# A change to a kernel

A Trainium2 kernel in raw Bass. Each change is traced through the code before it is run; then its result is given, and at the end why.

## The inputs

From the reference program:

~~~python
kernel_name = 'mk_xattn_seq_d1_seqx_r2_d6ad87'
~~~

The reference program's inputs, by name, type and shape:

~~~text
x: float32 [4, 2048, 640]
ctx_2048: float32 [4, 77, 1024]
fside_S_0: float32 [2048]
L0_xattn_W_q: float32 [640, 640]
L0_xattn_W_k: float32 [1024, 640]
L0_xattn_W_v: float32 [1024, 640]
L0_xattn_W_k_ip: float32 [1024, 640]
L0_xattn_W_v_ip: float32 [1024, 640]
L0_xattn_W_out: float32 [640, 640]
L0_xattn_b_out: float32 [640]
~~~

## The kernel

This version passes the check below. Parts that the changes do not touch are left out, as marked.

~~~python
from contextlib import ExitStack
import concourse.bass as bass
from concourse import mybir
F32 = mybir.dt.float32
F32R = mybir.dt.float32r
F16 = mybir.dt.float16
I32 = mybir.dt.int32
ALU = mybir.AluOpType
ACT = mybir.ActivationFunctionType
AX = mybir.AxisListType
RMAX = bass.bass_isa.ReduceOp.max
HEADS = 20
N_IP = 4
SEM_SCALE = 0.5
EPS = 1e-12
HG = 4
SUB = 4
TILE = 512
# ... lines 19 to 23 left out
def xattn_kernel(nc, x, ctx_in, mask, W_q, W_k, W_v, W_kip, W_vip, W_out, b_out, out):
    B, S, C = x.shape
    T_ALL, E = ctx_in.shape[1:]
    T = T_ALL - N_IP
    DH = C // HEADS
    P = 128
    CC = C // P
    EC = E // P
    NI = S // TILE
    SLOTS = NI * CC
    GK = HG * T_ALL
    XW = T + N_IP + 1 + DH
    COL_G, COL_ONE, COL_V = T, T + N_IP, T + N_IP + 1
    SPLIT = P - T
    IPR = HEADS * N_IP
    HALF = C // 2
    SCALE = float(DH) ** -0.5
    kt_d = nc.dram_tensor("kt_d", (B, CC, 2, P, T_ALL), F32, kind="Internal").ap()
    x_d = nc.dram_tensor("x_d", (B, 2, P, HEADS, XW), F16, kind="Internal").ap()
    vw_d = nc.dram_tensor("vw_d", (B, IPR + 1, 2, C), F32, kind="Internal").ap()
    top = ExitStack()
    with top:
        def tensors(stack):
            def sb(name, shape, dt):
                return stack.enter_context(nc.sbuf_tensor(name, shape, dt))
            return sb
        sb = tensors(top)
        def psum(name, dt=F32, cols=512):
            return top.enter_context(nc.psum_tensor(name, [P, cols], dt))
        def sem(name):
            return top.enter_context(nc.semaphore(name))
        ps_S = [psum("ps_S0"), psum("ps_S1")]
        ps_U = [psum("ps_U0"), psum("ps_U1")]
        ps_Q = psum("ps_Q")
        ps_M = psum("ps_M")
        ps_O = psum("ps_O")
        ps_PT = psum("ps_PT", F16, 1024)
        ident = sb("ident", [P, P], F32)
        ident16 = sb("ident16", [P, P], F16)
        wq = [sb("wq_hi", [P, CC, C], F32R), sb("wq_lo", [P, CC, C], F32R)]
        wo = [sb("wo_hi", [P, CC, C], F32R), sb("wo_lo", [P, CC, C], F32R)]
# ... lines 65 to 70 stand in the diff
    P, B, S, C, E, T, T_ALL, CC, EC = (g[k] for k in "P B S C E T T_ALL CC EC".split())
    XW, COL_G, COL_ONE, COL_V, IPR, HALF, DH, SPLIT = (
        g[k] for k in "XW COL_G COL_ONE COL_V IPR HALF DH SPLIT".split())
# ... lines 74 to 80 stand in the diff
    with stack:
        def sb(name, shape, dt):
            return stack.enter_context(nc.sbuf_tensor(name, shape, dt))
        def sem(name):
            return stack.enter_context(nc.semaphore(name))
        w_k = sb("w_k", [P, EC, C], F32)
        w_v = sb("w_v", [P, EC, C], F32)
        w_ip = sb("w_ip", [P, EC, C], F32)
        w_raw = sb("w_raw", [P, CC, C], F32)
# ... lines 90 to 126 stand in the diff
        with nc.Block() as block:
            @block.sync
            def _(sp):
                sp.dma_start(ctx_sb[:], ctx_in.rearrange("b t e -> t b e")).then_inc(ld_ctx, 16)
                sp.dma_start(w_k[:], g["W_k"].rearrange("(c p) n -> p c n", p=P)).then_inc(ld_wk, 16)
                sp.dma_start(w_ip[:], g["W_kip"].rearrange("(c p) n -> p c n", p=P)).then_inc(ld_wkip, 16)
                sp.dma_start(w_raw[:], g["W_q"].rearrange("(c p) n -> p c n", p=P)).then_inc(ld_wq, 16)
                sp.dma_start(w_v[:], g["W_v"].rearrange("(c p) n -> p c n", p=P)).then_inc(ld_wv, 16)
                sp.dma_start(mask_sb[:], g["mask"].rearrange("(k p) -> p k", p=P),
# ... lines 136 to 142 stand in the diff
                sp.wait_ge(k_hi, 2 * CC)
                sp.wait_ge(k_lo, 2 * CC)
# ... lines 145 to 169 stand in the diff
                nc.gpsimd.memset(ident[:], 0.0).then_inc(zeroed, 1)
                nc.gpsimd.memset(ident16[:], 0.0).then_inc(zeroed, 1)
                pool.wait_ge(zeroed, 2)
                for one in (ident, ident16):
                    nc.gpsimd.affine_select(out=one[:], in_=one[:], compare_op=ALU.not_equal, fill=1.0, base=0,
                                            pattern=[[-1, P]], channel_multiplier=1).then_inc(made_ident, 1)
                nc.gpsimd.memset(vip_bd[:], 0.0).then_inc(bd_zero, 1)
                for k in range(2):
                    pool.wait_ge(local_max, k + 1)
                    nc.gpsimd.partition_all_reduce(amax[:, 2 + k:3 + k], amax[:, k:k + 1], P, RMAX).then_inc(all_max, 1)
            @block.scalar
            def _(act):
                for b in range(B):
                    act.dma_start(ipn[b * N_IP:(b + 1) * N_IP, :], ctx_in[b, T:T_ALL, :]).then_inc(ld_ip, 16)
                for c in range(0, EC, 2):
                    act.wait_ge(tr_ready, c + 1)
                    nc.scalar.activation(ctxT[:, c].rearrange("p b t -> p (b t)"),
                                         ps_S[0][:, 0:B * T_ALL], ACT.Copy).then_inc(tr_even, 1)
                act.wait_ge(ld_ip, 16 * B)
                nc.scalar.activation(squares, ipn[:], ACT.Square, accum_out=ss[0:N16, 0:1]).then_inc(sq_ready, 1)
                for c in range(CC):
                    act.wait_ge(k_ready, c + 1)
                    psk = ps_U[c % 2]
                    nc.scalar.activation(kt[0][:, c, :, 0:T], psk[:, 0:B * T].rearrange("p (b t) -> p b t", b=B),
                                         ACT.Copy).then_inc(k_hi, 1)
                    nc.scalar.activation(kt[0][:, c, :, T:T_ALL],
                                         psk[:, B * T:B * T_ALL].rearrange("p (b n) -> p b n", b=B),
                                         ACT.Copy).then_inc(k_hi, 1)
# ... lines 198 to 236 stand in the diff
                def link(ins):
                    chain[0] += 1
                    ins.then_inc(dve, 1)
                    v.wait_ge(dve, chain[0])
                nc.vector.memset(kg16[:, :, 1, :], 0.0).then_inc(dve, 1)
                nc.vector.memset(kg16[:, :, 0, T_ALL:T_ALL + 1], 1.0).then_inc(dve, 1)
                chain[0] += 2
                link(nc.vector.memset(amax[:], 0.0))
                for c in range(1, EC, 2):
# ... lines 246 to 251 stand in the diff
                link(nc.vector.tensor_scalar(y.bitcast(I32), sq.bitcast(I32), -0.5, RSQRT_MAGIC, ALU.mult, ALU.add))
                for _ in range(4):
                    link(nc.vector.tensor_tensor(t, y, y, ALU.mult))
                    link(nc.vector.scalar_tensor_tensor(out=t, in0=t, scalar=-0.5, in1=sq, op0=ALU.mult, op1=ALU.mult))
                    link(nc.vector.scalar_tensor_tensor(out=y, in0=t, scalar=1.5, in1=y, op0=ALU.add, op1=ALU.mult))
                link(nc.vector.tensor_scalar(y, y, 1.0 / EPS, None, ALU.min))
                nc.vector.tensor_scalar(ipn[:], ipn[:], y, None, ALU.mult).then_inc(ipn_ready, 1)
                def key_lo(c):
                    v.wait_ge(k_hi, 2 * c + 2)
                    for s0, s1, t0, t1 in ((0, B * T, 0, T), (B * T, B * T_ALL, T, T_ALL)):
                        nc.vector.tensor_tensor(kt[1][:, c, :, t0:t1],
                                                ps_U[c % 2][:, s0:s1].rearrange("p (b t) -> p b t", b=B),
                                                kt[0][:, c, :, t0:t1].bitcast(F32), ALU.subtract).then_inc(k_lo, 1)
                key_lo(0)
                link(nc.vector.tensor_reduce(amax[0:T_ALL, 4:5], ctx_sb[:].rearrange("t b e -> t (b e)"), AX.X, ALU.max,
                                             apply_absolute_value=True))
                nc.vector.tensor_copy(amax[0:T_ALL, 0:1], amax[0:T_ALL, 4:5]).then_inc(local_max, 1)
                key_lo(1)
                v.wait_ge(wq_hi, 1)
                nc.vector.tensor_tensor(wq[1][:], w_raw[:], wq[0][:].bitcast(F32), ALU.subtract).then_inc(wq_lo, 1)
# ... lines 272 to 278 stand in the diff
                                             ALU.bitwise_and))
                link(nc.vector.reciprocal(ss[:, 6:7], ss[:, 4:5]))
# ... lines 281 to 288 stand in the diff
                v.wait_ge(kg_read, B)
                columns = ((0, T, ss[0:T, 8:9]), (T, T_ALL, ss[0:T, 9:10]))
                for c0, c1, sc in columns:
                    nc.vector.tensor_scalar(kg16[:, :, 0, c0:c1], kg_raw[:, :, c0:c1], sc, None,
                                            ALU.mult).then_inc(kg16_hi, 1)
                v.wait_ge(kg16_hi, 2)
                for c0, c1, sc in columns:
                    last = nc.vector.scalar_tensor_tensor(out=kg16[:, :, 1, c0:c1], in0=kg_raw[:, :, c0:c1],
                                                          scalar=sc, in1=kg16[:, :, 0, c0:c1],
# ... lines 298 to 326 stand in the diff
                link(nc.vector.tensor_scalar(ss[:, 5:6], amax[:, 3:4], 1e-30, None, ALU.max))
                link(nc.vector.tensor_scalar(ss[:, 5:6].bitcast(I32), ss[:, 5:6].bitcast(I32), 0x7F800000, None,
                                             ALU.bitwise_and))
                link(nc.vector.reciprocal(ss[:, 7:8], ss[:, 5:6]))
                nc.vector.tensor_scalar(ss[:, 10:11], ss[:, 7:8], float(2 ** 14), None, ALU.mult).then_inc(scaled, 1)
                link(nc.vector.tensor_scalar(inv_sv, ss[:, 5:6], float(2 ** -14), None, ALU.mult))
# ... lines 333 to 350 stand in the diff
                pe.wait_ge(ld_ctx, 16)
                for c in range(EC):
                    if c >= 2:
                        pe.wait_ge(tr_even if c % 2 == 0 else tr_odd, c // 2)
                    for b in range(B):
                        last = nc.tensor.transpose(ps_S[c % 2][:, b * T_ALL:(b + 1) * T_ALL],
                                                   ctx_sb[:, b, c * P:(c + 1) * P], ident[0:T_ALL, 0:T_ALL])
# ... lines 358 to 396 stand in the diff
                    if m >= 2:
                        pe.wait_ge(vt_read, m - 1)
                    for c in range(EC):
                        last = nc.tensor.matmul(ps_vt[m % 2][:, 0:B * T].rearrange("p (b t) -> p b t", b=B),
# ... lines 401 to 425 stand in the diff
    def has(self, n):
        return not (self.first and n < 0) and not (self.last and n >= 0)
    def count(self, per_batch, n):
        return self.b * per_batch + n
def main_loop(nc, top, g):
    P, B, S, C, T, T_ALL, CC = (g[k] for k in "P B S C T T_ALL CC".split())
    XW, COL_G, COL_ONE, COL_V, IPR, HALF, DH, SPLIT = (
        g[k] for k in "XW COL_G COL_ONE COL_V IPR HALF DH SPLIT".split())
    NI, SLOTS, GK, SCALE = (g[k] for k in "NI SLOTS GK SCALE".split())
    ps_S, ps_U, ps_Q, ps_M, ps_O, ps_PT = (g[k] for k in "ps_S ps_U ps_Q ps_M ps_O ps_PT".split())
    ident, ident16, wq, wo, mask_sb, inv_sv, inv_eps = (
        g[k] for k in "ident ident16 wq wo mask_sb inv_sv inv_eps".split())
    kt_d, x_d, vw_d, x, out = (g[k] for k in "kt_d x_d vw_d x out".split())
# ... lines 439 to 441 left out
    X_RING = NI
    assert NI == 4 and SLOTS % 4 == 0 and SLOTS % AT_RING == 0
    LT, LU = 2, 3
    PASSES = ((0, 0), (0, 1), (1, 0))
    STACK = (P, 2 * T - SPLIT)
    LO_B, HI, LO_A = 0, T - SPLIT, 2 * T - SPLIT
    Q_MMS = [(c, a, m) for c in range(CC) for a, m in PASSES]
    O_MMS = [(k, a, m) for k in range(CC + 1) for a, m in PASSES]
    Q_PARTS = 3
    Q_PIECE, O_PIECE = len(Q_MMS) // Q_PARTS, len(O_MMS) // 2
    def sb(name, shape, dt):
        return top.enter_context(nc.sbuf_tensor(name, shape, dt))
    def sem(name):
        return top.enter_context(nc.semaphore(name))
# ... lines 456 to 462 stand in the diff
    bias = [sb(f"bias{i}", [P, HG], F32) for i in range(2)]
    s_ip = [sb(f"s_ip{i}", [P, SUB * HG, N_IP], F32) for i in range(SIP_RING)]
    pr = [sb(f"pr{i}", [P, HG, T], F32) for i in range(P_RING)]
    ph = [sb(f"ph{i}", [P, HG, 2 * T], F16) for i in range(2)]
    pts = [sb(f"pts{i}", [P, HG, 2, P], F16) for i in range(2)]
    n2 = [sb(f"n2_{i}", [P, SUB * HG], F32) for i in range(2)]
    nd = [sb(f"nd{i}", [P, SUB * HG, N_IP + 1], F32) for i in range(2)]
    rd = [sb(f"rd{i}", [P, SUB * HG], F32) for i in range(2)]
    attn = [sb(f"attn{i}", [P, SUB, HG, DH], F32) for i in range(2)]
    aT = [[sb(f"aT{r}_{k}", [P, TILE], F32R) for k in range(2)] for r in range(AT_RING)]
    pip = sb("pip", [P, SUB, IPR + 1], F32)
    pipT = [sb(f"pipT{k}", [IPR + 1, TILE], F32R) for k in range(2)]
    NH = SUB * HG
    n2h, y, yt, rde, w_sem, fmx, se, three_halves = (
# ... lines 477 to 483 stand in the diff
    vw_loaded, cleared = sem("vw_loaded"), sem("cleared")
    xT_ready, xT_hi, xT_lo = sem("xT_ready"), sem("xT_hi_done"), sem("xT_lo_done")
    q_ready, q_hi, q_lo = sem("q_ready"), sem("q_hi_done"), sem("q_lo_done")
    s_ready, max_done, s_read, bias_ready = sem("s_ready"), sem("max_done"), sem("s_read"), sem("bias_ready")
    p_ready, ph_ready, pl_ready = sem("p_ready"), sem("ph_ready"), sem("pl_ready")
    pt_ready, pts_ready = sem("pt_ready"), sem("pts_ready")
    u_ready, nd_done, prod_done, rd_done, n2_done, attn_ready = (
        sem(n) for n in "u_ready nd_done prod_done rd_done n2_done attn_ready".split())
    aT_ready, aT_hi, aT_lo = sem("aT_ready"), sem("aT_hi_done"), sem("aT_lo_done")
    n2h_done, y0_ready, newton_step, y_ready = (sem(n) for n in "n2h_done y0_ready newton_step y_ready".split())
    rde_done, f_step, f_ready, ef_ready, se_done, rs_ready, mask_done, pip_ready = (
        sem(n) for n in "rde_done f_step f_ready ef_ready se_done rs_ready mask_done pip_ready".split())
    pT_ready, pT_hi, pT_lo = sem("pT_ready"), sem("pT_hi_done"), sem("pT_lo_done")
    o_ready, o_added = sem("o_ready"), sem("o_added")
# ... lines 498 to 501 left out
    OUT_AT = {(6, 3): (0, 0), (7, 0): (0, 1), (7, 1): (1, 0), (7, 2): (1, 1), (8, 0): (2, 0), (8, 1): (2, 1),
              (8, 2): (3, 0), (8, 3): (3, 1), (9, 0): (4, 0), (9, 2): (4, 1), (9, 3): (5, 0), (10, 0): (5, 1),
              (10, 2): (6, 0), (10, 3): (6, 1), (11, 0): (7, 0), (11, 1): (7, 1)}
    STORE_AT = {(7, 3): 0, (9, 0): 1, (10, 1): 2, (11, 2): 3}
    XT_AT = {(2, 3): (0, "M"), (3, 0): (1, "M"), (3, 1): (2, "Q"), (3, 2): (3, "M"), (3, 3): (4, "Q")}
    FIRST, LAST, TAIL = -4, SLOTS - 4, 7
# ... lines 508 to 515 stand in the diff
                todo.append(("q", slot + ahead, 0, part, "Q"))
        for back in range(3):
            if w.has(i - back) and (k + CC * back, s) in OUT_AT:
# ... lines 519 to 527 stand in the diff
    def before(slot, s):
        return (slot, s - 1) if s else (slot - 1, SUB - 1)
# ... lines 530 to 536 stand in the diff
                "out": (o_added, w.count(NI * OUTS, OUTS * i + c + 1))}[kind]
    def user_before(w, slot, s, entry):
        at = extras(w, slot, s)
        at = at[:at.index(entry)]
        for _ in range(UNITS):
# ... lines 542 to 547 left out
    def steps(w):
        for slot in range(FIRST, TAIL if w.last else LAST):
            for s in range(SUB):
                yield SUB * slot + s, slot, s
    with nc.Block() as block:
        @block.sync
        def _(sp):
            def turn(w):
                def rows(dram, i):
                    return dram[bass.ds(w.b + i // NI, 1)].rearrange("a (i s p) c -> (a i) p s c", s=SUB, p=P)[i % NI]
# ... lines 558 to 563 stand in the diff
                    if s == 0 and FIRST <= slot < FIRST + CC and not w.last:
                        kg = slot - FIRST
                        if w.first and kg == 0:
                            sp.wait_ge(cleared, 3)
                        if w.has(SUB * slot - 1):
                            sp.wait_ge(s_ready, w.count(UNITS, SUB * slot))
# ... lines 570 to 574 left out
                    if s == 0 and FIRST < slot <= FIRST + CC and not w.last:
                        kg = slot - FIRST - 1
                        if w.has(SUB * (slot - 1) - 1):
                            sp.wait_ge(u_ready, w.count(UNITS, SUB * (slot - 1)))
                        for tile, rows_used in enumerate(STACK):
                            sp.dma_start(xm[0:rows_used, tile, kg * HG:(kg + 1) * HG, :],
                                         x_d[bass.ds(w.b, 1)].rearrange("a k p h w -> (a k) p h w")
                                         [tile, 0:rows_used, kg * HG:(kg + 1) * HG, :]).then_inc(xm_loaded[kg], 16)
                    if s == 2 and slot == 6 and not w.last:
                        if w.has(-1):
                            sp.wait_ge(o_ready, w.count(NI * OUTS, 0))
                        sp.dma_start(vw[:].bitcast(F32),
                                     vw_d[bass.ds(w.b, 1)].rearrange("a r k c -> (a r) k c")).then_inc(vw_loaded, 16)
                    for back in (1, 2):
                        if w.has(i - back) and (k + CC * back, s) in STORE_AT:
                            j, q = i - back, STORE_AT[k + CC * back, s]
                            sp.wait_ge(o_added, w.count(NI * OUTS, OUTS * j + 2 * q + 2))
                            sp.dma_start(rows(out, j)[:, q], x_in[j % X_RING][:, q, :]).then_inc(x_stored[j % X_RING], 16)
# ... lines 593 to 596 left out
            for r in range(X_RING):
                sp.wait_ge(x_stored[r], 16 * SUB * B)
        @block.scalar
        def _(act):
            def turn(w):
                for t, slot, s in steps(w):
                    u = t - 1
                    if w.has(u):
# ... lines 605 to 608 left out
                        nc.scalar.activation(ph[u % 2][:, :, HI:LO_A], pr[u % P_RING][:], ACT.Copy).then_inc(ph_ready, 1)
                    for kind, i, c, _, m in finished(w, slot, s):
                        if kind == "x":
                            act.wait_ge(xT_ready, w.count(SLOTS, CC * i + c + 1))
                            if w.has(i - 1):
                                part = Q_MMS.index((c, *PASSES[-1])) // Q_PIECE
                                act.wait_ge(q_ready, w.count(Q_PARTS * SLOTS, Q_PARTS * (CC * i - 1) + part + 1))
                            nc.scalar.activation(xT[0][:, c, :], bank[m][:], ACT.Copy).then_inc(xT_hi, 1)
                        elif kind == "q":
                            act.wait_ge(q_ready, w.count(Q_PARTS * SLOTS, Q_PARTS * (i + 1)))
                            if w.has(i - 2):
                                act.wait_ge(s_ready, w.count(UNITS, SUB * (i - 1)))
                            nc.scalar.activation(qT[i % 2][0][:], ps_Q[:], ACT.Copy).then_inc(q_hi, 1)
                        elif kind == "attn":
# ... lines 623 to 625 left out
                            nc.scalar.activation(aT[i % AT_RING][0][:], ps_M[:], ACT.Copy, scale=inv_sv).then_inc(aT_hi, 1)
                        elif kind == "ip":
# ... lines 628 to 630 left out
                            nc.scalar.activation(pipT[0][:], ps_M[0:IPR + 1, :], ACT.Copy).then_inc(pT_hi, 1)
# ... lines 632 to 638 left out
                    if w.has(u):
# ... lines 640 to 642 left out
                        nc.scalar.activation(pts[u % 2][:].rearrange("t h k p -> t (h k p)"), ps_PT[:],
                                             ACT.Copy).then_inc(pts_ready, 1)
# ... lines 645 to 658 left out
        def _(pool):
# ... lines 660 to 664 left out
            LINKS = 4 * NEWTON - 1
            def turn(w):
                for t, slot, s in steps(w):
                    u = t - 1
                    if w.has(u):
# ... lines 670 to 672 left out
                        for col, t0, t1 in ((LO_A, 0, SPLIT), (LO_B, SPLIT, T)):
                            nc.gpsimd.tensor_tensor(ph[u % 2][:, :, col:col + t1 - t0], pr[u % P_RING][:, :, t0:t1],
                                                    ph[u % 2][:, :, HI + t0:HI + t1], ALU.subtract).then_inc(pl_ready, 1)
                    n = slot - 1
                    if s == 3 and w.has(n):
                        pool.wait_ge(y0_ready, w.count(SLOTS, n + 1))
                        link = LINKS * n
                        for it in range(NEWTON):
                            nc.gpsimd.tensor_tensor(yt[:], y[:], y[:], ALU.mult).then_inc(newton_step, 1)
                            pool.wait_ge(newton_step, w.count(LINKS * SLOTS, link + 1))
                            nc.gpsimd.tensor_tensor(yt[:], yt[:], n2h[:], ALU.mult).then_inc(newton_step, 1)
                            pool.wait_ge(newton_step, w.count(LINKS * SLOTS, link + 2))
                            nc.gpsimd.tensor_tensor(yt[:], three_halves[:], yt[:], ALU.subtract).then_inc(newton_step, 1)
                            pool.wait_ge(newton_step, w.count(LINKS * SLOTS, link + 3))
                            step = nc.gpsimd.tensor_tensor(y[:], y[:], yt[:], ALU.mult)
                            if it < NEWTON - 1:
                                step.then_inc(newton_step, 1)
                                pool.wait_ge(newton_step, w.count(LINKS * SLOTS, link + 4))
# ... lines 691 to 715 left out
        def _(v):
            def lo_part(dst, src, hi, hi_done, n, signal):
                v.wait_ge(hi_done, n)
                nc.vector.tensor_tensor(dst, src, hi.bitcast(F32), ALU.subtract).then_inc(signal, 1)
            def turn(w):
                def f_link(n, k):
                    v.wait_ge(f_step, w.count(4 * SLOTS, 4 * n + k))
                for t, slot, s in steps(w):
                    for kind, i, c, _, m in finished(w, slot, s):
                        if kind == "out":
                            v.wait_ge(o_ready, w.count(NI * OUTS, OUTS * i + c + 1))
                            half = x_in[i % X_RING][:, c // 2, (c % 2) * HALF:(c % 2 + 1) * HALF]
                            nc.vector.tensor_tensor(half, bank[m][:, 0:HALF], half, ALU.add).then_inc(o_added, 1)
# ... lines 729 to 826 left out
        def _(pe):
            def turn(w):
                for t, slot, s in steps(w):
# ... lines 830 to 868 left out
                    for entry in extras(w, slot, s):
                        kind, i, c, part, m = entry
# ... lines 871 to 903 left out
                        elif kind == "out":
                            q, h = divmod(c, 2)
                            cols = slice(h * HALF, (h + 1) * HALF)
# ... lines 907 to 927 left out
def kernel(**inputs):
# ... lines 929 to 934 left out
    for name in _INS:
        a = _np.ascontiguousarray(inputs[name])
        arrays[f"in_{name}_dram"] = a
        args.append(nc.dram_tensor(f"in_{name}_dram", a.shape, _mybir.dt.from_np(a.dtype), kind="ExternalInput").ap())
    args.append(nc.dram_tensor("out_0_dram", inputs["x"].shape, _mybir.dt.float32, kind="ExternalOutput").ap())
# ... lines 940 to 942 left out
~~~

## The check

Each version is built for the chip and then run in the instruction-level simulator with its race detector on. The run must end, and the outputs must be finite and agree with the reference within bounds. A version can fail by a data race, a semaphore race, a deadlock, NaN or inf, wrong values, a read of memory that it has not written, or a refusal by the build. The simulator fills memory that was never written with NaN and refuses most reads of bytes that still belong to an earlier tile. The race detector takes semaphore waits and drains, with what follows from them, as order. Queue order serves between TensorE's matmuls and transposes, except in the row-tile case below; on another engine it does not order a compute instruction's write after an earlier compute instruction's read, whatever the distance. It also counts as data races, when nothing orders them, two engines on one PSUM bank and 32-partition quadrant, reads included; two matmuls from different row tiles of one tiling mode into one bank and quadrant; and two Pool instructions in which different Q7 cores both read or both write the same 16 partitions, the cores being counted from each operand's start partition. A wait on an engine's compute instruction covers its earlier compute instructions. Most reads of SBUF or PSUM bytes last written under another tensor's name are refused, padding included.

## Change 1, to the kernel above

~~~diff
--- before.py
+++ after.py
@@ -65,6 +65,8 @@
         mask_sb = sb("mask_sb", [P, S // P], F32)
         inv = sb("inv", [P, 2], F32)
         inv_sv, inv_eps = inv[:, 0:1], inv[:, 1:2]
+        x_in0 = sb("x_in0", [P, SUB, C], F32)
+        x_loaded0 = sem("x_loaded0")
         prologue(nc, top, locals())
         main_loop(nc, top, locals())
 def prologue(nc, top, g):
@@ -74,7 +76,7 @@
     ps_S, ps_U, ps_Q, ps_M, ps_O = (g[k] for k in "ps_S ps_U ps_Q ps_M ps_O".split())
     ident, ident16, wq, wo, mask_sb, inv_sv, inv_eps = (
         g[k] for k in "ident ident16 wq wo mask_sb inv_sv inv_eps".split())
-    kt_d, x_d, vw_d, ctx_in = g["kt_d"], g["x_d"], g["vw_d"], g["ctx_in"]
+    kt_d, x_d, vw_d, ctx_in, x_in0, x_loaded0 = (g[k] for k in "kt_d x_d vw_d ctx_in x_in0 x_loaded0".split())
     GI = HG * N_IP
     N16 = B * N_IP
     stack = ExitStack()
@@ -90,37 +92,39 @@
         ctx_sb = sb("ctx_sb", [T_ALL, B, E], F32)
         ctxT = sb("ctxT", [P, EC, B, T_ALL], F32)
         ipn = sb("ipn", [N16, E], F32)
-        ipnT = sb("ipnT", [P, EC, N16], F32)
+        ipT = sb("ipT", [P, EC, B, N_IP], F32)
+        vip_sb = sb("vip_sb", [N16, C], F32)
         ss = sb("ss", [P, 16], F32)
         amax = sb("amax", [P, 16], F32)
-        kt = [sb("kt_hi", [P, CC, B, T_ALL], F32R), sb("kt_lo", [P, CC, B, T_ALL], F32R)]
+        kt_hi = x_in0[:].rearrange("p s c -> p (s c)")[:, 0:CC * B * T_ALL]
+        kt_hi = kt_hi.rearrange("p (c b t) -> p c b t", c=CC, b=B).bitcast(F32R)
+        kt = [kt_hi, sb("kt_lo", [P, CC, B, T_ALL], F32R)]
         vT = sb("vT", [P, CC, B * T], F32)
         kg_raw = sb("kg_raw", [T, B, T_ALL], F32)
         kg16 = sb("kg16", [T, B, 2, T_ALL + 1], F16)
         vip_bd = sb("vip_bd", [P, CC, B, HG, N_IP], F32)
-        xb = [sb(f"xb{i}", [T, 2, HEADS, XW], F16) for i in range(2)]
-        w_ip16 = w_ip[:].rearrange("p c n -> p (c n)").bitcast(F16)
-        n_xb = 2 * HEADS * XW
-        xb += [w_ip16[0:T, i * n_xb:(i + 1) * n_xb].rearrange("t (k h w) -> t k h w", k=2, w=XW) for i in range(2)]
+        xb = [sb("xb", [T, B // 2, 2, HEADS, XW], F16)]
+        w_k16 = w_k[0:T].rearrange("p c n -> p (c n)").bitcast(F16)[:, 0:B * HEADS * XW]
+        xb.append(w_k16.rearrange("t (b k h w) -> t b k h w", b=B // 2, k=2, w=XW))
         vw = [ctx_sb[0:B * GI].rearrange("t b e -> t (b e)")[:, 0:CC * C].rearrange("t (c n) -> t c n", c=CC).bitcast(F32R),
-              w_k[0:B * GI, 0:CC, :].bitcast(F32R)]
-        b_raw = w_k[0:1, CC, :]
-        b_sp = [w_k[0:1, CC + 1 + k, :].bitcast(F32R) for k in range(2)]
+              w_v[0:B * GI, 0:CC, :].bitcast(F32R)]
+        b_raw = w_v[0:1, CC, :]
+        b_sp = [w_v[0:1, CC + 1 + k, :].bitcast(F32R) for k in range(2)]
         squares = vT[0:N16].rearrange("p c n -> p (c n)")[:, 0:E]
         ld_ctx, ld_ip, ld_wk, ld_wkip, ld_wv, ld_wvip, ld_wq, ld_wo, ld_b, ld_mask = (
             sem(n) for n in "ld_ctx ld_ip ld_wk ld_wkip ld_wv ld_wvip ld_wq ld_wo ld_b ld_mask".split())
-        zeroed, made_ident, bd_zero, tr_ready, tr_even, tr_odd, ipn_ready, ipt_ready, ipt_read = (
-            sem(n) for n in "zeroed made_ident bd_zero tr_ready tr_even tr_odd ipn_ready ipt_ready ipt_read".split())
+        zeroed, made_ident, bd_zero, ip_ready, tr_ready, tr_even, tr_odd, ipn_ready, ipt_ready, ipt_read = (
+            sem(n) for n in "zeroed made_ident bd_zero ip_ready tr_ready tr_even tr_odd ipn_ready ipt_ready ipt_read".split())
         k_ready, k_hi, k_lo, kg_ready, kg_read, kg16_hi, kg16_ready = (
             sem(n) for n in "k_ready k_hi k_lo kg_ready kg_read kg16_hi kg16_ready".split())
         vt_ready, vt_read, vt_max, v_ready, xg_hi, xv_hi, x_lo = (
             sem(n) for n in "vt_ready vt_read vt_max v_ready xg_hi xv_hi x_lo".split())
-        vip_ready, vip_read, vw_ready, vw_hi, vw_lo = (
-            sem(n) for n in "vip_ready vip_read vw_ready vw_hi vw_lo".split())
+        vip_ready, vip_copied, vipt_ready, vip_read, vw_ready, vw_hi, vw_lo = (
+            sem(n) for n in "vip_ready vip_copied vipt_ready vip_read vw_ready vw_hi vw_lo".split())
         wq_hi, wq_lo, wo_hi, wo_lo, b_hi, b_lo = (sem(n) for n in "pwq_hi pwq_lo pwo_hi pwo_lo pb_hi pb_lo".split())
-        dve, local_max, all_max, scaled, stored, sq_ready = (
-            sem(n) for n in "dve local_max all_max scaled stored sq_ready".split())
-        ps_vw = [ps_O, ps_M]
+        dve, local_max, all_max, scaled, kt_stored, stored, sq_ready = (
+            sem(n) for n in "dve local_max all_max scaled kt_stored stored sq_ready".split())
+        ps_vw = [ps_U[0], ps_U[1]]
         ps_vt = [ps_U[0], ps_U[1]]
         ps_v = [ps_S[0], ps_S[1], ps_O, ps_M]
         VC = (CC - 1) * P
@@ -136,7 +140,6 @@
                              allow_slow_non_contiguous=True).then_inc(ld_mask, 16)
                 sp.wait_ge(k_ready, CC)
                 sp.dma_start(w_ip[:], g["W_vip"].rearrange("(c p) n -> p c n", p=P)).then_inc(ld_wvip, 16)
-                sp.dma_start(b_raw, g["b_out"].rearrange("(a n) -> a n", a=1)).then_inc(ld_b, 16)
                 sp.wait_ge(wq_hi, 1)
                 sp.wait_ge(wq_lo, 1)
                 sp.dma_start(w_raw[:], g["W_out"].rearrange("(c p) n -> p c n", p=P)).then_inc(ld_wo, 16)
@@ -145,25 +148,31 @@
                 for part in range(2):
                     for b in range(B):
                         sp.dma_start(kt_d[b, :, part].rearrange("c p t -> p c t"),
-                                     kt[part][:, :, b, :].bitcast(F32)).then_inc(stored, 16)
+                                     kt[part][:, :, b, :].bitcast(F32)).then_inc(kt_stored, 16)
+                sp.wait_ge(kt_stored, 16 * 2 * B)
+                sp.dma_start(x_in0[:], g["x"][0, 0:TILE].rearrange("(s p) c -> p s c", p=P)).then_inc(x_loaded0, 16)
+                sp.wait_ge(vt_ready, CC)
+                sp.dma_start(b_raw, g["b_out"].rearrange("(a n) -> a n", a=1)).then_inc(ld_b, 16)
+                for pair in range(B // 2):
+                    for tile, row, part, lo_t, hi_t in ((0, 0, 0, 0, T), (0, T, 0, 0, SPLIT),
+                                                        (1, 0, 0, SPLIT, T), (1, T - SPLIT, 1, 0, T)):
+                        if part == 0:
+                            sp.wait_ge(xv_hi, B + 2 * pair + 2)
+                        else:
+                            sp.wait_ge(x_lo, B + 2 * pair + 2)
+                        sp.dma_start(x_d[2 * pair:2 * pair + 2, tile, row:row + hi_t - lo_t].rearrange("b t h w -> t b h w"),
+                                     xb[pair][lo_t:hi_t, :, part]).then_inc(stored, 16)
                 sp.wait_ge(b_hi, 1)
                 sp.wait_ge(b_lo, 1)
                 for part in range(2):
                     for b in range(B):
                         sp.dma_start(vw_d[b, IPR:IPR + 1, part], b_sp[part].bitcast(F32)).then_inc(stored, 16)
-                sp.wait_ge(vw_hi, 2 * CC)
-                sp.wait_ge(vw_lo, 2 * CC)
-                for part in range(2):
+                for part, done in ((0, vw_hi), (1, vw_lo)):
+                    sp.wait_ge(done, 2 * CC)
                     for b in range(B):
                         sp.dma_start(vw_d[b, 0:IPR, part].rearrange("(c r) n -> r c n", r=GI),
                                      vw[part][b * GI:(b + 1) * GI].bitcast(F32)).then_inc(stored, 16)
-                for b in range(B):
-                    sp.wait_ge(x_lo, B + b + 1)
-                    for tile, row, part, lo_t, hi_t in ((0, 0, 0, 0, T), (0, T, 0, 0, SPLIT),
-                                                        (1, 0, 0, SPLIT, T), (1, T - SPLIT, 1, 0, T)):
-                        sp.dma_start(x_d[b, tile, row:row + hi_t - lo_t],
-                                     xb[b][lo_t:hi_t, part]).then_inc(stored, 16)
-                sp.wait_ge(stored, 16 * (2 * B + 2 * B + 2 * B + 4 * B))
+                sp.wait_ge(stored, 16 * (2 * B + 2 * B + 2 * B))
                 sp.wait_ge(ld_mask, 16)
             @block.gpsimd
             def _(pool):
@@ -198,39 +207,33 @@
                     if c == 1:
                         act.wait_ge(ld_wq, 16)
                         nc.scalar.activation(wq[0][:], w_raw[:], ACT.Copy).then_inc(wq_hi, 1)
-                act.wait_ge(ld_b, 16)
-                nc.scalar.activation(b_sp[0], b_raw, ACT.Copy).then_inc(b_hi, 1)
                 act.wait_ge(ld_wo, 16)
                 nc.scalar.activation(wo[0][:], w_raw[:], ACT.Copy).then_inc(wo_hi, 1)
-                def gram_hi(b):
-                    act.wait_ge(kg16_ready, 1)
-                    nc.scalar.activation(xb[b][:, 0, :, 0:COL_V],
+                act.wait_ge(kg16_ready, 1)
+                for b in range(B):
+                    nc.scalar.activation(xb[b // 2][:, b % 2, 0, :, 0:COL_V],
                                          kg16[:, b, 0, :].unsqueeze(1).to_broadcast([T, HEADS, COL_V]),
                                          ACT.Copy).then_inc(xg_hi, 1)
-                gram_hi(0)
-                gram_hi(1)
-                act.wait_ge(vip_ready, 1)
-                gram_hi(2)
-                gram_hi(3)
                 for m in range(CC):
                     act.wait_ge(vt_ready, m + 1)
                     nc.scalar.activation(vT[:, m, :], ps_vt[m % 2][:, 0:B * T], ACT.Copy).then_inc(vt_read, 1)
-                    if m == 0:
-                        for n in range(2 * CC):
-                            c, h = divmod(n, 2)
-                            act.wait_ge(vw_ready, n + 1)
-                            nc.scalar.activation(vw[0][:, c, h * HALF:(h + 1) * HALF], ps_vw[n % 2][0:B * GI, 0:HALF],
-                                                 ACT.Copy).then_inc(vw_hi, 1)
                 act.wait_ge(scaled, 1)
                 act.wait_ge(v_ready, B)
                 for b in range(B):
-                    nc.scalar.activation(xb[b][:, 0, (CC - 1) * HG:HEADS, COL_V:XW],
+                    nc.scalar.activation(xb[b // 2][:, b % 2, 0, (CC - 1) * HG:HEADS, COL_V:XW],
                                          ps_Q[0:T, b * P:(b + 1) * P].rearrange("t (h d) -> t h d", d=DH),
                                          ACT.Copy, scale=ss[0:T, 10:11]).then_inc(xv_hi, 1)
                 for b in range(B):
-                    nc.scalar.activation(xb[b][:, 0, 0:(CC - 1) * HG, COL_V:XW],
+                    nc.scalar.activation(xb[b // 2][:, b % 2, 0, 0:(CC - 1) * HG, COL_V:XW],
                                          ps_v[b][0:T, 0:VC].rearrange("t (h d) -> t h d", d=DH),
                                          ACT.Copy, scale=ss[0:T, 10:11]).then_inc(xv_hi, 1)
+                act.wait_ge(ld_b, 16)
+                nc.scalar.activation(b_sp[0], b_raw, ACT.Copy).then_inc(b_hi, 1)
+                for n in range(2 * CC):
+                    c, h = divmod(n, 2)
+                    act.wait_ge(vw_ready, n + 1)
+                    nc.scalar.activation(vw[0][:, c, h * HALF:(h + 1) * HALF], ps_vw[n % 2][0:B * GI, 0:HALF],
+                                         ACT.Copy).then_inc(vw_hi, 1)
             @block.vector
             def _(v):
                 chain = [0]
@@ -246,6 +249,9 @@
                     v.wait_ge(tr_ready, c + 1)
                     nc.vector.tensor_copy(ctxT[:, c].rearrange("p b t -> p (b t)"),
                                           ps_S[1][:, 0:B * T_ALL]).then_inc(tr_odd, 1)
+                v.wait_ge(tr_even, EC // 2)
+                v.wait_ge(tr_odd, EC // 2)
+                nc.vector.tensor_copy(ipT[:], ctxT[:, :, :, T:T_ALL]).then_inc(ip_ready, 1)
                 v.wait_ge(sq_ready, 1)
                 sq, y, t = ss[0:N16, 1:2], ss[0:N16, 2:3], ss[0:N16, 3:4]
                 link(nc.vector.tensor_scalar(sq, ss[0:N16, 0:1], TINY, None, ALU.max))
@@ -272,7 +278,9 @@
                 for c in range(2, CC):
                     key_lo(c)
                 v.wait_ge(ipt_ready, 1)
-                nc.vector.tensor_copy(ipnT[:], ps_M[:, 0:EC * N16].rearrange("p (c n) -> p c n", c=EC)).then_inc(ipt_read, 1)
+                v.wait_ge(ip_ready, 1)
+                nc.vector.tensor_copy(ctxT[:, :, :, T:T_ALL],
+                                      ps_M[:, 0:EC * N16].rearrange("p (c b n) -> p c b n", c=EC, b=B)).then_inc(ipt_read, 1)
                 v.wait_ge(all_max, 1)
                 link(nc.vector.tensor_scalar(ss[:, 4:5], amax[:, 2:3], 1e-30, None, ALU.max))
                 link(nc.vector.tensor_scalar(ss[:, 4:5].bitcast(I32), ss[:, 4:5].bitcast(I32), 0x7F800000, None,
@@ -281,8 +289,6 @@
                 link(nc.vector.tensor_scalar(ss[:, 8:9], ss[:, 6:7], ss[:, 6:7], K_SCALE, ALU.mult, ALU.mult))
                 link(nc.vector.tensor_scalar(ss[:, 9:10], ss[:, 6:7], G_SCALE, None, ALU.mult))
                 link(nc.vector.tensor_scalar(inv_eps, ss[:, 4:5], 1.0 / (EPS * G_SCALE), None, ALU.mult))
-                v.wait_ge(b_hi, 1)
-                nc.vector.tensor_tensor(b_sp[1], b_raw, b_sp[0].bitcast(F32), ALU.subtract).then_inc(b_lo, 1)
                 for b in range(B):
                     v.wait_ge(kg_ready, b + 1)
                     nc.vector.tensor_copy(kg_raw[:, b, :], ps_S[b % 2][0:T, 0:T_ALL]).then_inc(kg_read, 1)
@@ -298,29 +304,15 @@
                                                           op0=ALU.mult, op1=ALU.subtract)
                     link(last)
                 nc.vector.memset(ss[:, 15:16], 0.0).then_inc(kg16_ready, 1)
-                v.wait_ge(vip_ready, 1)
-                v.wait_ge(bd_zero, 1)
-                for j in range(HG):
-                    r = slice(j * DH, (j + 1) * DH)
-                    nc.vector.tensor_copy(vip_bd[r, :, :, j, :],
-                                          ps_M[r, 0:CC * N16].rearrange("p (c b n) -> p c b n", c=CC, b=B)
-                                          ).then_inc(vip_read, 1)
                 for b in range(B):
-                    link(nc.vector.tensor_copy(xb[b][:, 1, :, 0:COL_V],
+                    link(nc.vector.tensor_copy(xb[b // 2][:, b % 2, 1, :, 0:COL_V],
                                                kg16[:, b, 1, :].unsqueeze(1).to_broadcast([T, HEADS, COL_V])))
+                v.wait_ge(wo_hi, 1)
+                nc.vector.tensor_tensor(wo[1][:], w_raw[:], wo[0][:].bitcast(F32), ALU.subtract).then_inc(wo_lo, 1)
                 for m in range(CC):
                     v.wait_ge(vt_read, m + 1)
                     nc.vector.tensor_reduce(amax[:, 8 + m:9 + m], vT[:, m, :], AX.X, ALU.max,
                                             apply_absolute_value=True).then_inc(vt_max, 1)
-                    if m == 0:
-                        for n in range(2 * CC):
-                            c, h = divmod(n, 2)
-                            cols = slice(h * HALF, (h + 1) * HALF)
-                            v.wait_ge(vw_hi, n + 1)
-                            nc.vector.tensor_tensor(vw[1][:, c, cols], ps_vw[n % 2][0:B * GI, 0:HALF],
-                                                    vw[0][:, c, cols].bitcast(F32), ALU.subtract).then_inc(vw_lo, 1)
-                        v.wait_ge(wo_hi, 1)
-                        nc.vector.tensor_tensor(wo[1][:], w_raw[:], wo[0][:].bitcast(F32), ALU.subtract).then_inc(wo_lo, 1)
                 v.wait_ge(vt_max, CC)
                 nc.vector.tensor_reduce(amax[:, 1:2], amax[:, 8:8 + CC], AX.X, ALU.max).then_inc(local_max, 1)
                 v.wait_ge(all_max, 2)
@@ -333,18 +325,36 @@
                 v.wait_ge(scaled, 1)
                 v.wait_ge(xv_hi, B)
                 for b in range(B):
-                    nc.vector.scalar_tensor_tensor(out=xb[b][:, 1, (CC - 1) * HG:HEADS, COL_V:XW],
+                    nc.vector.scalar_tensor_tensor(out=xb[b // 2][:, b % 2, 1, (CC - 1) * HG:HEADS, COL_V:XW],
                                                    in0=ps_Q[0:T, b * P:(b + 1) * P].rearrange("t (h d) -> t h d", d=DH),
                                                    scalar=ss[0:T, 10:11],
-                                                   in1=xb[b][:, 0, (CC - 1) * HG:HEADS, COL_V:XW],
+                                                   in1=xb[b // 2][:, b % 2, 0, (CC - 1) * HG:HEADS, COL_V:XW],
                                                    op0=ALU.mult, op1=ALU.subtract).then_inc(x_lo, 1)
                 for b in range(B):
                     v.wait_ge(xv_hi, B + b + 1)
-                    nc.vector.scalar_tensor_tensor(out=xb[b][:, 1, 0:(CC - 1) * HG, COL_V:XW],
+                    nc.vector.scalar_tensor_tensor(out=xb[b // 2][:, b % 2, 1, 0:(CC - 1) * HG, COL_V:XW],
                                                    in0=ps_v[b][0:T, 0:VC].rearrange("t (h d) -> t h d", d=DH),
                                                    scalar=ss[0:T, 10:11],
-                                                   in1=xb[b][:, 0, 0:(CC - 1) * HG, COL_V:XW],
+                                                   in1=xb[b // 2][:, b % 2, 0, 0:(CC - 1) * HG, COL_V:XW],
                                                    op0=ALU.mult, op1=ALU.subtract).then_inc(x_lo, 1)
+                v.wait_ge(b_hi, 1)
+                nc.vector.tensor_tensor(b_sp[1], b_raw, b_sp[0].bitcast(F32), ALU.subtract).then_inc(b_lo, 1)
+                for h in range(2):
+                    v.wait_ge(vip_ready, h + 1)
+                    nc.vector.tensor_copy(vip_sb[:, h * HALF:(h + 1) * HALF], ps_U[h][0:N16, 0:HALF]).then_inc(vip_copied, 1)
+                v.wait_ge(vipt_ready, 1)
+                v.wait_ge(bd_zero, 1)
+                for j in range(HG):
+                    r = slice(j * DH, (j + 1) * DH)
+                    nc.vector.tensor_copy(vip_bd[r, :, :, j, :],
+                                          ps_S[0][r, 0:CC * N16].rearrange("p (c b n) -> p c b n", c=CC, b=B)
+                                          ).then_inc(vip_read, 1)
+                for n in range(2 * CC):
+                    c, h = divmod(n, 2)
+                    cols = slice(h * HALF, (h + 1) * HALF)
+                    v.wait_ge(vw_hi, n + 1)
+                    nc.vector.tensor_tensor(vw[1][:, c, cols], ps_vw[n % 2][0:B * GI, 0:HALF],
+                                            vw[0][:, c, cols].bitcast(F32), ALU.subtract).then_inc(vw_lo, 1)
             @block.tensor
             def _(pe):
                 pe.wait_ge(made_ident, 2)
@@ -358,39 +368,31 @@
                     last.then_inc(tr_ready, 1)
                 pe.wait_ge(tr_even, EC // 2)
                 pe.wait_ge(tr_odd, EC // 2)
+                pe.wait_ge(ip_ready, 1)
                 for m in range(CC):
                     if m >= 2:
                         pe.wait_ge(k_lo, 2 * (m - 1))
-                    for lo_c, hi_c, t0, t1, w, ld in ((0, B * T, 0, T, w_k, ld_wk), (B * T, B * T_ALL, T, T_ALL, w_ip, ld_wkip)):
+                    for lo_c, hi_c, rows, w, ld in ((0, B * T, ctxT[:, :, :, 0:T], w_k, ld_wk),
+                                                    (B * T, B * T_ALL, ipT[:], w_ip, ld_wkip)):
                         pe.wait_ge(ld, 16)
                         for c in range(EC):
                             last = nc.tensor.matmul(
                                 ps_U[m % 2][:, lo_c:hi_c].rearrange("p (b t) -> p b t", b=B),
-                                w[:, c, m * P:(m + 1) * P], ctxT[:, c, :, t0:t1], start=c == 0, stop=c == EC - 1)
+                                w[:, c, m * P:(m + 1) * P], rows[:, c], start=c == 0, stop=c == EC - 1)
                     last.then_inc(k_ready, 1)
                 pe.wait_ge(ipn_ready, 1)
                 for c in range(EC):
                     last = nc.tensor.transpose(ps_M[:, c * N16:(c + 1) * N16], ipn[:, c * P:(c + 1) * P],
                                                ident[0:N16, 0:N16])
                 last.then_inc(ipt_ready, 1)
+                pe.wait_ge(ipt_read, 1)
                 for b in range(B):
                     if b >= 2:
                         pe.wait_ge(kg_read, b - 1)
                     for c in range(EC):
-                        nc.tensor.matmul(ps_S[b % 2][0:T, 0:T], ctxT[:, c, b, 0:T], ctxT[:, c, b, 0:T],
-                                         start=c == 0, stop=c == EC - 1)
-                    pe.wait_ge(ipt_read, 1)
-                    for c in range(EC):
-                        last = nc.tensor.matmul(ps_S[b % 2][0:T, T:T_ALL], ctxT[:, c, b, 0:T],
-                                                ipnT[:, c, b * N_IP:(b + 1) * N_IP], start=c == 0, stop=c == EC - 1)
+                        last = nc.tensor.matmul(ps_S[b % 2][0:T, 0:T_ALL], ctxT[:, c, b, 0:T], ctxT[:, c, b, :],
+                                                start=c == 0, stop=c == EC - 1)
                     last.then_inc(kg_ready, 1)
-                pe.wait_ge(ld_wvip, 16)
-                for m in range(CC):
-                    for c in range(EC):
-                        last = nc.tensor.matmul(
-                            ps_M[:, m * N16:(m + 1) * N16].rearrange("p (b t) -> p b t", b=B),
-                            w_ip[:, c, m * P:(m + 1) * P], ctxT[:, c, :, T:T_ALL], start=c == 0, stop=c == EC - 1)
-                last.then_inc(vip_ready, 1)
                 pe.wait_ge(ld_wv, 16)
                 pe.wait_ge(k_lo, 2 * CC)
                 for m in range(CC):
@@ -401,25 +403,35 @@
                                                 w_v[:, c, m * P:(m + 1) * P], ctxT[:, c, :, 0:T],
                                                 start=c == 0, stop=c == EC - 1)
                     last.then_inc(vt_ready, 1)
-                    if m == 0:
-                        pe.wait_ge(vip_read, HG)
-                        pe.wait_ge(ld_wo, 16)
-                        for n in range(2 * CC):
-                            c, h = divmod(n, 2)
-                            if n >= 2:
-                                pe.wait_ge(vw_lo, n - 1)
-                            last = nc.tensor.matmul(ps_vw[n % 2][0:B * GI, 0:HALF],
-                                                    vip_bd[:, c].rearrange("p b j n -> p (b j n)"),
-                                                    w_raw[:, c, h * HALF:(h + 1) * HALF], start=True, stop=True)
-                            last.then_inc(vw_ready, 1)
                 pe.wait_ge(kg_read, B)
-                pe.wait_ge(vw_lo, 2 * CC)
                 pe.wait_ge(vt_read, CC)
                 for b in range(B):
                     for m in range(CC):
                         dst = ps_v[b][0:T, m * P:(m + 1) * P] if m < CC - 1 else ps_Q[0:T, b * P:(b + 1) * P]
                         last = nc.tensor.transpose(dst, vT[:, m, b * T:(b + 1) * T], ident[:])
                     last.then_inc(v_ready, 1)
+                pe.wait_ge(ld_wvip, 16)
+                for h in range(2):
+                    for c in range(EC):
+                        last = nc.tensor.matmul(ps_U[h][0:N16, 0:HALF], ipT[:, c].rearrange("p b n -> p (b n)"),
+                                                w_ip[:, c, h * HALF:(h + 1) * HALF], start=c == 0, stop=c == EC - 1)
+                    last.then_inc(vip_ready, 1)
+                pe.wait_ge(vip_copied, 2)
+                pe.wait_ge(x_lo, B + 1)
+                for c in range(CC):
+                    last = nc.tensor.transpose(ps_S[0][:, c * N16:(c + 1) * N16], vip_sb[:, c * P:(c + 1) * P],
+                                               ident[0:N16, 0:N16])
+                last.then_inc(vipt_ready, 1)
+                pe.wait_ge(vip_read, HG)
+                pe.wait_ge(ld_wo, 16)
+                for n in range(2 * CC):
+                    c, h = divmod(n, 2)
+                    if n >= 2:
+                        pe.wait_ge(vw_lo, n - 1)
+                    last = nc.tensor.matmul(ps_vw[n % 2][0:B * GI, 0:HALF],
+                                            vip_bd[:, c].rearrange("p b j n -> p (b j n)"),
+                                            w_raw[:, c, h * HALF:(h + 1) * HALF], start=True, stop=True)
+                    last.then_inc(vw_ready, 1)
 class Window:
     def __init__(self, b, first=False, last=False):
         self.b, self.first, self.last = b, first, last
@@ -456,7 +468,7 @@
     kbd = sb("kbd", [P, 2, CC, GK], F32R)
     xm = sb("xm", [P, 2, HEADS, XW], F16)
     vw = sb("vw_sb", [IPR + 1, 2, C], F32R)
-    x_in = [sb(f"x_in{i}", [P, SUB, C], F32) for i in range(X_RING)]
+    x_in = [g["x_in0"]] + [sb(f"x_in{i}", [P, SUB, C], F32) for i in range(1, X_RING)]
     xT = [sb("xT_hi", [P, CC, TILE], F32R), sb("xT_lo", [P, CC, TILE], F32R)]
     qT = [[sb(f"qT{r}_{k}", [P, TILE], F32R) for k in range(2)] for r in range(2)]
     smax = [sb(f"smax{i}", [P, HG], F32) for i in range(2)]
@@ -477,7 +489,7 @@
         sb(n, [P, NH], F32) for n in "n2h y yt rde w_sem fmx se three_halves".split())
     f = sb("f", [P, NH, N_IP], F32)
     ef = sb("ef", [P, NH, N_IP], F32)
-    x_loaded = [sem(f"x_loaded{i}") for i in range(X_RING)]
+    x_loaded = [g["x_loaded0"]] + [sem(f"x_loaded{i}") for i in range(1, X_RING)]
     x_stored = [sem(f"x_stored{i}") for i in range(X_RING)]
     kbd_loaded = [sem(f"kbd_loaded{k}") for k in range(CC)]
     xm_loaded = [sem(f"xm_loaded{k}") for k in range(CC)]
@@ -508,8 +520,6 @@
     def extras(w, slot, s):
         todo = []
         i, k = divmod(slot, CC)
-        if s == 1 and w.has(slot - 2):
-            todo.append(("attn", slot - 2, 0, 0, "M"))
         if (k, s) in Q_AT:
             ahead, part = Q_AT[k, s]
             if w.has(slot + ahead):
@@ -519,9 +529,11 @@
                 half, part = OUT_AT[k + CC * back, s]
                 entry = ("out", i - back, half, part, "Q" if w.last and i - back == -1 and half % 2 else "O")
                 todo.insert(len(todo) - 1 if todo and todo[-1][0] == "q" and todo[-1][3] < 2 else len(todo), entry)
+        if s == 1 and w.has(slot - 2):
+            todo.append(("attn", slot - 2, 0, 0, "M"))
         if (k, s) in XT_AT and w.has(i + 1):
             c, m = XT_AT[k, s]
-            todo.append(("x", i + 1, c, 0, m))
+            todo.append(("x", i + 1, c, 0, "MOQMO"[c] if w.first and i + 1 == 0 else m))
         if k == 1 and s == 2 and w.has(i - 1):
             todo.append(("ip", i - 1, 0, 0, "M"))
         return todo
@@ -530,7 +542,7 @@
     def finished(w, slot, s):
         last_part = {"q": Q_PARTS - 1, "out": 1}
         done = [e for e in extras(w, *before(slot, s)) if e[3] == last_part.get(e[0], 0)]
-        return sorted(done, key=lambda e: e[0] != "q")
+        return sorted(done, key=lambda e: ("out", "q").index(e[0]) if e[0] in ("out", "q") else 2)
     def emptied(w, kind, i, c):
         return {"x": (xT_lo, w.count(SLOTS, CC * i + c + 1)), "q": (q_lo, w.count(SLOTS, i + 1)),
                 "attn": (aT_lo, w.count(SLOTS, i + 1)), "ip": (pT_lo, w.count(NI, i + 1)),
@@ -558,6 +570,8 @@
                 for t, slot, s in steps(w):
                     i, k = divmod(slot, CC)
                     if s == 0 and k == 1 and w.has(i + 1):
+                        if w.first and i + 1 == 0:
+                            continue
                         if w.has(i + 1 - X_RING):
                             sp.wait_ge(x_stored[(i + 1) % X_RING], w.count(16 * SUB, 0))
                         sp.dma_start(x_in[(i + 1) % X_RING][:], rows(x, i + 1)).then_inc(x_loaded[(i + 1) % X_RING], 16)
~~~

### Trace

1. The diff, in order.
 - x_in0 and x_loaded0 move to `top`.
 - kt_hi becomes a view of x_in0. xb is one tensor plus an F16 view of w_k. vw[1], b_raw and b_sp move from w_k to w_v. ps_vw becomes ps_U. ipT, vip_sb, ip_ready, vip_copied, vipt_ready and kt_stored are new.
 - SP: kt stores count on kt_stored, x_in0 loads early, b_raw loads after vt_ready, and x_d is stored in pairs.
 - ACT and DVE: bias split and vw work move to the end; normalised ip rows go back into ctxT.
 - PE: K uses ipT, the gram matmul is one group, and vip runs late through ps_U, vip_sb and ps_S[0].
 - Main loop: x_in[0] is x_in0; the order of extras, banks of the first x transposes and the sort in `finished` change; SP gets a `continue`.

2. Sizes. "MOQMO"[c] and XT_AT give CC = 5, so C = 640, DH = 32 and XW = T + 37. `ps_v` has four entries and ps_Q takes `b * P`, so B = 4. The factory's `STACK` needs 2T - (128 - T) <= 128, so T <= 85. With T = 77, kt_hi takes 5*4*81 = 1620 of x_in0's 2560 words. The w_k view takes 4*20*114 = 9120 halves; b_sp's index CC + 2 = 7 needs EC >= 8, giving at least 10240. Both fit.

3. Is x_in0 loaded over kt_hi before its readers end? SP waits `kt_stored, 16 * 2 * B` = 128, eight stores of 16. DVE's reads of kt[0] in key_lo are covered by `sp.wait_ge(k_lo, 2 * CC)`. The bytes keep one tensor name. Closed.

4. ctxT overwrite. `ip_ready` follows waits for both tr_even and tr_odd at EC // 2, so all transposed chunks are present. DVE waits `ip_ready, 1` itself before writing `ctxT[:, :, :, T:T_ALL]`, which orders its own write after its own read. PE's K matmuls now read `ipT[:]`, and the gram matmuls wait `ipt_read, 1`. Closed.

5. w_k reused as xb[1]. ACT's first write follows all five k_ready waits, so PE has finished w_k; DVE writes after key_lo(4), which descends from k_ready 5. Pair DMA 0 waits xv_hi 4+0+2 = 6 and x_lo 6; pair 1 waits 8. These cover earlier gram columns by the same engine. Stores: 2 pairs * 4 = 8 = 2B, bias 8, vw 8; the final wait is 16*24. The counts agree.

6. w_v reuse. b_raw's DMA follows `vt_ready, CC`, so PE has finished w_v. vw[1] is written after vw_hi, which follows vw_ready on PE after all vt matmuls. Closed.

7. PSUM. vip matmuls write ps_U after `vt_read, CC`; DVE reads ps_U[h] on vip_ready h+1 while PE may fill the other bank. PE then waits `vip_copied, 2`, after which vipt goes to ps_S[0]; DVE's last x_lo precedes vip_copied in its stream, and ACT's reads precede x_lo. vw matmul n=0 into ps_U[0] follows vip_read 4; n=2 waits vw_lo 1; the last, n=9, waits 8. Closed.

8. Circular waits in the prologue? SP blocks at xv_hi; ACT reaches those before its ld_b wait, and DVE reaches x_lo before b_hi. The b_raw DMA is already issued by then. ld_wvip and ld_wo are issued before the vt_ready wait. No cycle.

9. The SP hunk of the main loop:
 `if s == 0 and k == 1 and w.has(i + 1):` then `if w.first and i + 1 == 0: continue`.
 The intent is to skip x tile 0, which x_in0 already holds. What else does this loop pass hold? The `for t, slot, s in steps(w)` body continues with the kbd load, xm load, vw load and stores. `FIRST = -4`, so the first trip has slot = -4, s = 0, and divmod(-4, 5) = (-1, 1). So k = 1, i + 1 = 0, and `has(0)` holds when not last. The `continue` fires on the first trip.

10. Same trip, next block: `if s == 0 and FIRST <= slot < FIRST + CC and not w.last`, kg = slot - FIRST = 0. Inside stands `if w.first and kg == 0: sp.wait_ge(cleared, 3)`. That is the only trip with kg == 0 in the first window. It is jumped over, so the wait for `cleared` never executes, and the kbd load for kg 0 in this window is lost.

11. Next trips: s = 1..3 of slot -4 issue nothing in this queue. Slot -3, s = 0: k = 2, so no x load; kg = 1, and the `cleared` test is false. `w.has(SUB * slot - 1)` is has(-13), false when first, so no s_ready wait. The kbd load for kg 1 issues at once. The xm block also runs, kg = 0, with has(-17) false, so that DMA issues too. No wait stands between the Block's start and these DMAs.

12. What does `cleared` guard? The clearing instructions are in left-out lines. The wait of 3 sits at the head of the kbd load, and kbd ([P, 2, CC, GK], loaded piecewise) is the natural thing to clear. Clears of kbd or xm on another engine are now unordered with these DMA writes. Issue order says nothing across queues, and the Trainium skill's DMA page makes the completion semaphore the ordering. Two unordered writes to the same bytes follow.

13. The lost kg 0 load also leaves kbd_loaded[0] 16 short. If PE waits on it for unit 0, as its existence implies, PE stops there; SP's next load of kg 0 belongs to window 1 and waits s_ready from window 0. That would be a hang, reached only after the early DMAs have run.

14. Other loop changes, briefly. x_loaded[0] receives one 16 from the prologue in place of the skipped one, so its count holds. First-window x tiles spread over M, O and Q; the bank waits for these lie partly in left-out lines.

15. Weighing. The prologue closes place by place. The `continue` on the first trip removes both the `cleared` wait and a load. The unguarded DMAs meet the clears at the start of the loop, before the engines starve; the hang comes later. The forecast is a data race between clearing writes and the kbd or xm loads, with deadlock next.

Verdict before the run: it fails with a data race (chance of passing: 3 in 100).

### Result

The version failed with a data race.

~~~text
RaceCondition: Single-core race (core 0)
WRITE(kbd) without proper synchronization with prior op WRITE(kbd) which is Pool instruction #14, but this WRITE is only synchronized with Pool instructions through #13. The current op is SDMA packets on HWDGE queue of SP (qSPDynamicHW) engines 0,1,2,3,4,5,6,7,8,9,10,11,12,13,14,15 (#42 on engine 0).
Prior Instruction I-4126 :  PL Memset out=[dt.float32@kbd_set:[[3080, 128], [1, 3080]]] mode=Const constant=0  update:S[cleared]++1
Current Instruction I-705 :  SP DMACopy out=[dt.float32@kbd_set+308:[[3080, 32], [1540, 2], [1, 77]]] in=[dt.float32@kt_d_set+19712:[[77, 32], [9856, 2], [1, 77]]] queue=qSPDynamicHW mode=Copy oob_is_err=True cce_op=AluOpType.bypass single_packet=False ant_dge_precooked=True  update:S[kbd_loaded1]+=16
~~~

## Trying a fix

Steps 10 to 12: Pool's zeroing `Memset` of kbd (`cleared`) meets SP's kg 1 load at `kbd_set+308`, counted on `kbd_loaded1`; 308 is HG * T_ALL, so T_ALL is 77. Only the x load should be skipped; its condition is the place. No other printed `continue` exists.

~~~diff
--- before.py
+++ after.py
@@ -570,7 +570,5 @@
                 for t, slot, s in steps(w):
                     i, k = divmod(slot, CC)
-                    if s == 0 and k == 1 and w.has(i + 1):
-                        if w.first and i + 1 == 0:
-                            continue
+                    if s == 0 and k == 1 and w.has(i + 1) and not (w.first and i + 1 == 0):
                         if w.has(i + 1 - X_RING):
                             sp.wait_ge(x_stored[(i + 1) % X_RING], w.count(16 * SUB, 0))
~~~

Slot -4 now falls through to the kbd block, so SP executes `sp.wait_ge(cleared, 3)` before every kbd and xm load, and `kbd_loaded[0]` gets its 16 back. Tile 0 is still loaded once, by the prologue. What remains is a second fault in code the run had not reached: the new order of `extras` and the first window's banks M, O and Q, whose waits are partly unprinted. Their users look consistent, so a pass is likely. Chance of passing: 86 in 100.

The patched version passed the check.

The pass confirms that moving the condition into the `if` restores the `cleared` wait and the kg 0 load while tile 0 is still loaded once; it was not run on a chip. The patch cures the fault and gives up nothing of the change. The second fault that the try named as remaining did not show in the run. The forecast's "gets its 16 back" is likely too low: the message's DMA covers 32 of 128 partitions and adds 16, so four such loads would give 64.

## Why change 1 failed

The deciding rule comes from the check: a write must be ordered after another engine's earlier write to the same bytes by waits or drains, with what follows from them, and program order on SP's queue says nothing about Pool.

Before the change the first trip loaded x and then reached `if w.first and kg == 0: sp.wait_ge(cleared, 3)`, the only wait on `cleared` in SP's printed lines. All later kbd and xm loads stood behind it in that queue.

A chip would be harmed too: by the Trainium skill's architecture page engines synchronise only through semaphores, so the memset may land after the loaded keys. Besides, the kg 0 keys are not loaded in that window.

The trace in hindsight. The forecast was right, by the right cause: steps 9 to 11 decided it. Step 2's "With T = 77" is false: T_ALL is 77, so T = 73 and XW = 110. Its 1620 words become 5*4*77 = 1540 and its 9120 halves become 4*20*110 = 8800; both still fit. Step 12 guessed from left-out lines that kbd is what `cleared` guards; the message settles that for kbd, and names no xm write. Step 13's "16 short" has the same likely error as the forecast of the try. Its hang rests on PE lines left out and was not run; the patched version issues the kg 0 load, so that cause is absent there. Step 14 left the first-window bank waits open; the patched version keeps those banks and passed the check.

To carry over. When a `continue` is added to skip one DMA inside a long loop body, list every later block of that same trip, above all one-time waits tied to the first trip, and check that none that must still run is skipped with it.
